# A change to a kernel

A Trainium2 kernel in raw Bass. Each change is traced through the code before it is run; then its result is given, and at the end why.

## The inputs

The reference program's inputs, by name, type and shape:

~~~text
x: float32 [16, 512, 128]
adj: float32 [512, 512]
L0_gnn_alpha_train: float32 [512]
L0_gnn_w: float32 [128, 128]
L0_gnn_d: float32 [128]
L0_gnn_fc_in_w: float32 [128, 128]
L0_gnn_fc_in_b: float32 [128]
L1_gnn_W1: float32 [128, 128]
L1_gnn_b1: float32 [128]
L1_gnn_W2: float32 [128, 128]
L1_gnn_b2: float32 [128]
~~~

## The kernel

This version passes the check below. Parts that the changes do not touch are left out, as marked.

~~~python
import math
import itertools
import numpy as np
import concourse.bass as bass
from concourse import mybir
from contextlib import ExitStack
F32 = mybir.dt.float32
ALU = mybir.AluOpType
ACT = mybir.ActivationFunctionType
AX = mybir.AxisListType
P = 128
N = 512
T = N // P
D = 128
B = 16
C = B * D
STEPS = 8
BINOMIAL = [[math.comb(n, i) for i in range(STEPS + 1)] for n in range(STEPS + 1)]
DT = 1.0 / STEPS
LEVELS = [4, 8, 16, 32, 64, 128, 256, 512]
PACKED = [b for b in LEVELS if b < P]
PRODUCTS_FROM = 32
NORMS_FROM = 390
EPS = 2.0 ** -24
LN_EPS = 1e-5
TINY = 1e-34
BIG = 1024.0
CHAIN = 8
PANEL = 16
SPARK = 1e-16
STEP3 = 3
EULER_GROUPS = 127
EULER_UNITS = 551
PARTS = 3
PIECES = 128
REPEATS = {4: 11, 3: 16, 2: 21}
DOT_WIDTH = 128
NORMS_AT_ONCE = 2
NEWTON = 5
SAFE = 2.0 ** -12
INV = 7
def shape_constants():
    p = np.arange(P)
    k = (np.arange(T)[None, :] * P + p[:, None])[:, :, None]
    c = np.arange(N)[None, None, :]
    q = np.arange(P)
    sib = np.zeros((P, INV, P))
    for s in range(INV):
        w = 1 << s
        sib[:, s] = (p[:, None] // (2 * w) == q[None] // (2 * w)) & (p[:, None] // w != q[None] // w)
    return {
        "c_ident": np.concatenate([np.eye(P), np.eye(P)[:, :1]], 1),
        "c_before": (c < k).reshape(P, T * N),
        "c_notafter": (BIG * (c <= k)).reshape(P, T * N),
        "c_iota": np.broadcast_to(np.arange(N)[None], (P, N)),
        "c_base": np.stack([(k[:, :, 0] // b) * b for b in LEVELS] +
                           [0.5 ** 0.5 * (k[:, :, 0] % b == b // 2 - 1) for b in LEVELS] +
                           [0.5 ** 0.5 * (k[:, :, 0] % b == b // 2) for b in LEVELS] +
                           [k[:, :, 0] % 2 == 0], 1).reshape(P, (3 * len(LEVELS) + 1) * T),
        "c_own": np.stack([(p[:, None] // b == q[None] // b) for b in PACKED + [2]], 1).reshape(P, (len(PACKED) + 1) * P),
        "c_lanes": np.concatenate([p[:, None] % b == np.arange(b)[None] for b in PACKED] +
                                  [np.arange(b)[None] < p[:, None] % b for b in PACKED] +
                                  [BIG * (np.arange(b)[None] <= p[:, None] % b) for b in PACKED], 1),
        "c_sib": sib.reshape(P, INV * P),
        "c_upper": (q[None] > p[:, None]),
        "c_lower": (q[None] < p[:, None]),
    }
class Chain:
    def __init__(self, eng, sem):
        self.eng, self.sem, self.n = eng, sem, 0
    def __call__(self, ins):
        self.post(ins)
        self.sync()
    def post(self, ins):
        ins.then_inc(self.sem, 1)
        self.n += 1
    def sync(self):
        self.eng.wait_ge(self.sem, self.n)
    def mark(self, ins):
        self.post(ins)
        return self.n
    def wait(self, number):
        self.eng.wait_ge(self.sem, number)
    def restart(self):
        self.sync()
        self.eng.sem_clear(self.sem)
        self.n = 0
def take(eng, sem):
    eng.wait_ge(sem, 1)
    eng.sem_clear(sem)
def wide(ap, n):
    return ap.unsqueeze(2).broadcast_to([ap.shape[0], ap.shape[1], n])
def eig_gnn(nc, x, adj, alpha, w, d, fcw, fcb, W1, b1, W2, b2, consts, out, stop=99):
    ctx = ExitStack()
    with ctx:
        def sb(name, shape):
            return ctx.enter_context(nc.sbuf_tensor(name, shape, F32))
        def sem(name):
            return ctx.enter_context(nc.semaphore(name))
        ps = [ctx.enter_context(nc.psum_tensor(f"ps{i}", [P, N], F32)) for i in range(8)]
        ident = sb("ident", [P, P + 1])
        big = sb("big", [P, 2 * PARTS * T * N // 2])
        iota = big[:, 5632:6144]
        G = sb("G", [P, STEPS, P])
        leafsel = big[:, 5120:5632]
        base4 = sb("base4", [P, 3 * len(LEVELS) + 1, T])
        own = sb("own", [P, len(PACKED) + 1, P])
        sib = sb("sib", [P, INV, P])
        upper = sb("upper", [P, P])
        lower = sb("lower", [P, P])
        before = sb("before", [P, T, N])
        notafter = sb("notafter", [P, T, N])
        ones = sb("ones", [P, P])
        xs = sb("xs", [P, T, C])
        h = sb("h", [P, T, C])
        hT = sb("hT", [P, B * N])
# ... lines 117 to 131 left out
        A = big[:, 0:2048].rearrange("p (t n) -> p t n", t=T)
        whole = big[:, 3072:5120].rearrange("p (t n) -> p t n", t=T)
        AsT = sb("AsT", [P, T, N])
        UR = sb("UR", [P, 2 * T * N])
        U = UR[:, 0:T * N].rearrange("p (t n) -> p t n", t=T)
# ... lines 137 to 190 left out
        w_ready = sem("w_ready")
        unit_q_ready = sem("unit_q_ready")
        pivot_y_ready = sem("pivot_y_ready")
# ... lines 194 to 305 left out
        split = ctx.enter_context(nc.sbuf_tensor("split", [P, 4, 2 * T], BF16))
# ... lines 307 to 323 left out
        NPART = 3
        m1w = m1[:, :, :].rearrange("p t n -> p (t n)")
        lnr = hT[:, 4 * N:4 * N + 6 * T * B].rearrange("p (q i) -> p q i", q=6)
        GROUPS = B // 4
        lnu = AsT[:, 0, 0:6 * GROUPS * T * 4].rearrange("p (q u b) -> p q u b", q=6, b=4)
        def back_unit(u):
            grp, m = u // T, u % T
            return grp, m, slice(grp * N, (grp + 1) * N)
        def back_units_at(n):
            grp, m = (n - 6) // 4, (n - 6) % 4
            return [grp * T + m] if n >= 6 and grp < GROUPS - 1 else []
        couplings4 = base4[:, len(LEVELS):2 * len(LEVELS), :]
        by_group = lambda v: v.rearrange("p (a b) -> p a b", a=T)
        reflectors_t = AsT
        WN, WNt, WB, WBt = (by_group(AsT[:, i, :]) for i in range(T))
        WX, WXt = by_group(leafsel[:, :]), by_group(eye[:, :, :].rearrange("p a b -> p (a b)"))
        WS1, WS2 = G[:, 0:T, :], G[:, T:2 * T, :]
        WX1, WX2 = (w.rearrange("p a b -> p (a b)") for w in (WS1, WS2))
        UT = junk_a[:, :]
        feat = [m3[:, 0, :], m3[:, 1, :]]
        hid = [m3[:, 2, :], m3[:, 3, :]]
        def windows(b):
            wl = max(b, P)
            return [(w, wl, range(w // P, (w + wl) // P)) for w in range(0, N, wl)]
        def window(b, j):
            wl = max(b, P)
            w0 = j * P // wl * wl
            return slice(w0, w0 + wl)
        NOTE = small[:, 23:24]
        S0, RN, Q, RQ, HK, RB, SG, GT, GZ, INVB, NINVB, U1, TMP, P0, BETAQ, RB0, HAL = (small[:, i:i + 1] for i in range(17))
        NA, CY = small[:, 44:49], small[:, 50:52]
        XN, N2, AL = (NA[:, i:i + 1] for i in (2, 3, 4))
        corr, y, z, ucN, tcol, y0, acorr, yq = (c4[:, i, :] for i in range(8))
        MB, MBS = small[:, 32:33], small[:, 34:36]
        scratch = [junk[:, :], eye[:, :, :].rearrange("p a b -> p (a b)"), leafsel[:, :], iota[:, :]]
        panel_rows = [junk_a[0:2 * PANEL, :], qrow[0:2 * PANEL, :]]
        in_halves = big[:, :].bitcast(BF16).rearrange("p (b q t n) -> p b q t n", b=2, q=PARTS, t=T)
        parts = [in_halves[:, i] for i in range(2)]
        narrow_mats = [own[:, i, :] for i in range(2)]
        own16 = own[:, 2, :].bitcast(BF16)
        ident16 = own16[:, 0:P]
        pairs16 = UR[:, :].bitcast(BF16).rearrange("p (t n s h) -> p t n s h", t=T, s=2, h=2)
        xsp = cw[:, 0:12].rearrange("p (t c) -> p t c", c=3)
        xsp16 = cw[:, 0:12].bitcast(BF16).rearrange("p (t c h) -> p t c h", c=3, h=2)
        pair_masks, xm2, tcol2 = (cw[:, 12 + 8 * i:20 + 8 * i].rearrange("p (t s) -> p t s", s=2) for i in range(3))
        xmn2, w2 = (cw[:, 40 + 8 * i:48 + 8 * i].rearrange("p (t s) -> p t s", s=2) for i in range(2))
        zw, unit_q, SPART = cw[:, 36:40], cw[:, 56:57], cw[:, 58:60]
        banks = [ps[0], ps[1], ps[5]]
        def tiles_on(k):
            return slice((k + 1) // P, T)
        def window_of(k):
            tp = (k + 1) // P
            return tp, T - tp, (k + 1) % P
        def panels():
            for kb in range(PANEL, N - 1, PANEL):
                tp, n_on, pp = window_of(kb)
                if kb + steps_of(n_on) < N - 1:
                    yield kb, tp, n_on
        def steps_of(n_on):
            return 5 + n_on if n_on > 1 else 4
        first_pair, current = [0] * N, [0] * N
        for i, (kb, tp, n_on) in enumerate(panels()):
            for k in range(kb + steps_of(n_on), N):
                first_pair[k], current[k] = kb, (i + 1) % 2
        panel_at = {kb: (i, tp, n_on) for i, (kb, tp, n_on) in enumerate(panels())}
        narrow_from = next(k for k in range(N) if window_of(k)[1] == 1)
        last_wide = max(kb for kb in panel_at if panel_at[kb][2] > 1)
        ready_number, copied_number, rest_number = {}, {}, {}
        for kb, (index, t0, n0) in panel_at.items():
            for step in range(steps_of(n0)):
                if step < 2 or step - 2 < n0:
                    ready_number[kb, step] = len(ready_number) + 1
                if n0 > 1 and 0 <= step - 5 < n0:
                    copied_number[kb, "second", step - 5] = len(copied_number) + 1
                if step in (1, 2):
                    copied_number[kb, "rows", step - 1] = len(copied_number) + 1
                if n0 > 1 and 0 <= step - 3 < n0:
                    copied_number[kb, "first", step - 3] = len(copied_number) + 1
                if n0 > 1 and 0 <= step - 5 < n0:
                    rest_number[kb, "third", step - 5] = len(rest_number) + 1
                if n0 > 1 and 0 <= step - 4 < n0:
                    rest_number[kb, "second", step - 4] = len(rest_number) + 1
        copied_before = {kb: copied_number[kb, "rows", 0] - 1 for kb in panel_at}
        def panel_stage(k):
            kb = k - k % PANEL
            if kb in panel_at and k - kb < steps_of(panel_at[kb][2]):
                return (kb, k - kb) + panel_at[kb]
            return None
        stored_t = list(itertools.accumulate(int(window_of(k)[1] > (1 if (k + 2) % P else 2)) for k in range(N - 1)))
        def column_of(k, tiles, s):
            return pairs[:, tiles, k, s]
        units_of, halves_of = [], []
        for k in range(N - 1):
            n_on, panel = window_of(k)[1], panel_stage(k)
            wanted = (0, 1, 0) if n_on == 4 or n_on == 3 and panel or n_on == 2 and k % 8 == 7 else (0, 1, 1) if n_on > 1 else (0, 0, 0)
            extra = (0, 0, 0) if n_on > 1 else (0, 1, 2)
            if k < 8:
                wanted, extra = (0, 0, 0), (0, 4, 0)
            left = EULER_UNITS - sum(sum(u) for u in units_of)
            if left < sum(wanted):
                wanted, extra = (0, 0, 0), (0, 1, 2)
            units_of.append(wanted)
            halves_of.append(extra)
        def euler_units(k):
            return units_of[k]
        SCALES_AT = NORMS_FROM + 2 * T * B // NORMS_AT_ONCE + 4
        LAST_SCALED = SCALES_AT + 4 + T * B // NORMS_AT_ONCE
        def norms_at(k, place):
            if NORMS_FROM <= k < SCALES_AT - 4 or SCALES_AT + 4 <= k < LAST_SCALED:
                return 1
            return int(k == SCALES_AT - 4 and place == 0)
        Mrow, AH = before, notafter
        Mt, M2t, M3t = AsT, m1, m2
        powers = [ident[:, 0:P]] + [h[:, (i // 4), 3 * N + (i % 4) * P:3 * N + (i % 4 + 1) * P] for i in range(STEPS)]
        ones_chain = h[:, 2, 3 * N:3 * N + 36].rearrange("p (t v) -> p t v", t=T)
        offset_cols, binomials, offsets = (h[:, 2, 3 * N + 40 + 12 * i:3 * N + 49 + 12 * i] for i in range(3))
        offset_rows = h[0:STEPS + 1, 2, 3 * N + P:3 * N + 2 * P]
        ones_rows = h[0:STEPS + 1, 3, 3 * N:4 * N]
        offset_field = sib[:, 0:T, :]
        terms = [G[:, i, :] for i in range(STEPS)] + [fcwT[:, :]]
        Zt = [[hT[:, (r * 4 + i) * N:(r * 4 + i + 1) * N] for i in range(4)] for r in range(STEP3)]
        middle = hT[:, 12 * N:16 * N].rearrange("p (t n) -> p t n", t=T)
        @block.sync
        def _(sp):
            sp.dma_start(m1[:, :, :], adj.rearrange("(j p) n -> p j n", p=P)).then_inc(adj_loaded, 16)
            sp.dma_start(ident[:, :], consts["c_ident"]).then_inc(tables_loaded, 16)
            sp.dma_start(lower[:, :], consts["c_lower"]).then_inc(tables_loaded, 16)
            sp.dma_start(al4[:, :], alpha.rearrange("(j p) -> p j", p=P), allow_slow_non_contiguous=True).then_inc(alpha_loaded, 16)
            for dst, src in ((dcol, d), (b1col, b1), (fcbcol, fcb)):
                sp.dma_start(dst[:, :], src.rearrange("(p o) -> p o", o=1)).then_inc(weights_loaded, 16)
            sp.dma_start(b2_r[:, :], b2.partition_broadcast(P)).then_inc(weights_loaded, 16)
            for dst, src in ((wmat, w), (fcw_s, fcw), (W1s, W1), (W2s, W2)):
                sp.dma_start(dst[:, :], src).then_inc(weights_loaded, 16)
            for j in range(T):
                sp.dma_start(xs[:, j, :].rearrange("p (b d) -> p b d", b=B),
                             x[:, j * P:(j + 1) * P, :].rearrange("b p d -> p b d")).then_inc(x_loaded, 16)
            sp.dma_start(base4[:, :, :], consts["c_base"].rearrange("p (a b) -> p a b", a=3 * len(LEVELS) + 1)).then_inc(masks_loaded, 16)
            sp.dma_start(upper[:, :], consts["c_upper"]).then_inc(masks_loaded, 16)
            sp.wait_ge(euler_stored, EULER_GROUPS)
            sp.dma_start(sib[:, :, :], consts["c_sib"].rearrange("p (a b) -> p a b", a=INV)).then_inc(masks_loaded, 16)
            sp.wait_ge(tridiagonal_ready, 1)
            sp.dma_start(own[:, :, :], consts["c_own"].rearrange("p (a b) -> p a b", a=len(PACKED) + 1)).then_inc(masks_loaded, 16)
            sp.wait_ge(x_normalised, T * B)
            sp.dma_start(lane_tables, consts["c_lanes"]).then_inc(lane_tables_loaded, 16)
            sp.dma_start(iota[:, :], consts["c_iota"]).then_inc(iota_loaded, 16)
            sp.wait_ge(diagonal_ready, 1)
            for dst, name in ((before[:, :, :], "c_before"), (notafter[:, :, :], "c_notafter")):
                sp.dma_start(dst, consts[name].rearrange("p (a b) -> p a b", a=T)).then_inc(late_tables_loaded, 16)
            if stop <= 4:
                sp.wait_ge(new_vectors_stored, len(LEVELS) + 1)
                return
            for u in range(GROUPS * T):
                grp, m, cols = back_unit(u)
                sp.wait_ge(result_ready, 4 * (u + 1))
                sp.dma_start(out[4 * grp:4 * grp + 4, m * P:(m + 1) * P, :].rearrange("b p d -> p b d"),
                             xs[:, m, cols].rearrange("p (b d) -> p b d", b=4)).then_inc(result_written, 16)
            sp.wait_ge(result_written, 16 * GROUPS * T)
        @block.tensor
        def _(pe):
            pe.wait_ge(ones_ready, 1)
            pe.wait_ge(adj_loaded, 16)
            for m in range(T):
                for j in range(T):
                    last = nc.tensor.matmul(ps[0][:, m:m + 1], m1[:, j, m * P:(m + 1) * P], ones[:, 0:1],
                                            start=(j == 0), stop=(j == T - 1))
            last.then_inc(column_sums_ready, 1)
            pe.wait_ge(tables_loaded, 16 * 2)
            for m in range(T):
                for j in range(T):
                    last = nc.tensor.transpose(ps[1 + m][:, j * P:(j + 1) * P], m1[:, j, m * P:(m + 1) * P],
                                               ident[:, 0:P])
                last.then_inc(adj_transposed, 1)
            def spread(bank, column, t=0):
                for j in range(t, T):
                    last = nc.tensor.transpose(bank[:, j * P:(j + 1) * P], column[:, j:j + 1].broadcast_to([P, P]),
                                               ident[:, 0:P])
                return last
            pe.wait_ge(inverse_roots_ready, 1)
            spread(ps[0], c4[:, 10, :]).then_inc(inverse_roots_row_ready, 1)
            def euler():
                n = 0
# ... lines 505 to 581 left out
                n += 1
                yield
                pe.wait_ge(x_loaded, 16 * T)
                for grp in range(4):
                    cols = slice(grp * N, (grp + 1) * N)
                    for i in range(4):
                        b = grp * 4 + i
                        pe.wait_ge(euler_stored, n - 1)
                        for j in range(T):
                            last = nc.tensor.transpose(ps[6 + n % 2][:, tile(j)], xs[:, j, b * D:(b + 1) * D], ident[:, 0:P])
                            if j == 1:
                                yield
                        last.then_inc(euler_ready, 1)
                        n += 1
                        yield
                        for mat in (Mt, M2t):
                            pe.wait_ge(euler_stored, n - 1)
                            for j in range(T):
                                last = nc.tensor.matmul(ps[6 + n % 2][:, :], xs[:, j, b * D:(b + 1) * D], mat[:, j, :],
                                                        start=(j == 0), stop=(j == T - 1))
                                if j < T - 1:
                                    yield
                            last.then_inc(euler_ready, 1)
                            n += 1
                            yield
                    if grp == 0:
                        pe.wait_ge(terms_ready, 1)
                    for third in (2, 1, 0):
                        for m in range(T):
                            pe.wait_ge(euler_stored, n if m == 0 else n - 1)
                            if third < 2:
                                for j in range(T):
                                    nc.tensor.matmul(ps[6 + n % 2][:, :], M3t[:, j, tile(m)], h[:, j, cols] if third else middle[:, j, :],
                                                     start=(j == 0), stop=False)
                                    yield
                            if third == 0:
                                nc.tensor.matmul(ps[6 + n % 2][:, :].rearrange("p (b d) -> p b d", b=4), ident[:, 0:P],
                                                 offset_field[:, m:m + 1, :].broadcast_to([P, 4, D]), start=False, stop=False)
                            for i in range(4):
                                for r in range(STEP3):
                                    last = nc.tensor.matmul(ps[6 + n % 2][:, tile(i)], Zt[r][i][:, tile(m)], terms[STEP3 * third + r],
                                                            start=(third == 2 and r == 0), stop=(r == STEP3 - 1 and (third == 2 or i == 3)))
                                if i < 3:
                                    yield
                            last.then_inc(euler_ready, 1)
                            n += 1
                            yield
            def reflected_product(k):
                tp, n_on, pp = window_of(k)
                if n_on >= 2:
                    pe.wait_ge(z_ready, 2 * k + 2)
                    nc.tensor.matmul(ps[4][:, 64:66], ones[:, :], SPART, start=True, stop=True).then_inc(s_ready, 1)
                else:
                    pe.wait_ge(zq_ready, k + 1)
                    nc.tensor.matmul(ps[4][:, 64:66], z[:, 0:1].broadcast_to([P, P]), flat[:, tp, 2 * k:2 * k + 4:3],
                                     start=True, stop=True).then_inc(s_ready, 1)
            def keep_clock(k, place):
                for _ in range(halves_of[k][place]):
                    nc.tensor.matmul(ps[0 if place == 1 else 2][:, 2 * P:4 * P].rearrange("p (a d) -> p a d", a=2), ident[:, 0:P],
                                     ident[:, 0:P].unsqueeze(1).broadcast_to([P, 2, P]), start=True, stop=True)
            state = euler()
            adds_done = 0
            for k in range(N - 1):
                tp, n_on, pp = window_of(k)
                first, npend = first_pair[k], k - first_pair[k]
                final = k == N - 2
                x_of = lambda j: pairs[:, j, k, 1:2]
                one = ident[:, pp:pp + 1]
                over = lambda col: col.broadcast_to([P, P])
                switched = k and current[k] != current[k - 1]
                def pivot_row():
                    if npend:
                        pe.wait_ge(r_ready, k)
                        repeats = DOT_WIDTH // (2 * npend)
                        nc.tensor.matmul(ps[4][:, P:P + 2 * npend * repeats].rearrange("p (r l) -> p r l", r=repeats), over(one),
                                         flat[:, tp, 2 * first:2 * k].unsqueeze(1).broadcast_to([P, repeats, 2 * npend]),
                                         start=True, stop=True).then_inc(pivot_row_ready, 1)
                def tile_product(m):
                    for j in range(tp, T):
                        for q in range(PARTS):
                            repeats = 1 if j == T - 1 and q == PARTS - 1 else REPEATS[n_on]
                            last = nc.tensor.matmul(ps[3][:, PIECES + 64 * m:PIECES + 64 * m + 3 * repeats].rearrange("p (r c) -> p r c", c=3),
                                                    parts[current[k]][:, q, j, m * P:(m + 1) * P],
                                                    xsp16[:, j:j + 1, :, 1].broadcast_to([P, repeats, 3]), start=(j == tp and q == 0),
                                                    stop=(j == T - 1 and q == PARTS - 1))
                    return last
                if k == narrow_from:
                    reflected_product(k - 1)
                pe.wait_ge(x_ready, k + 1)
                if k:
                    pe.wait_ge(u_ready, k)
                for j in range(tp, T):
                    width = DOT_WIDTH if j < T - 1 else 2 * npend + 3
                    last = nc.tensor.matmul(ps[2][:, 0:width], over(x_of(j)), flat[:, j, 2 * first:2 * first + width],
                                            start=(j == tp), stop=(j == T - 1))
                last.then_inc(dots_ready, 1)
                if n_on > 1:
                    pe.wait_ge(split_ready, k + 1)
                    pe.wait_ge(x_copied, k + 1)
                    if k == 0:
                        pe.wait_ge(part_stored, PARTS * T)
                    if switched:
                        pe.wait_ge(panel_rest, rest_number[first, "third", panel_at[first][2] - 1])
                    tile_product(tp)
                    if k:
                        reflected_product(k - 1)
                    for m in range(tp + 1, T - 1):
                        tile_product(m)
                    if n_on == T:
                        pivot_row()
                    tile_product(T - 1).then_inc(products_ready, 1)
                    if n_on < T:
                        pivot_row()
                else:
                    if k > narrow_from:
                        reflected_product(k - 1)
                    else:
                        pe.wait_ge(panel_copied, copied_number[last_wide, "first", panel_at[last_wide][2] - 1])
                    if not final:
                        if switched:
                            pe.wait_ge(panel_added, adds_done)
                        nc.tensor.matmul(ps[3][:, P:2 * P], narrow_mats[current[k]], over(x_of(tp)),
                                         start=True, stop=True).then_inc(y0_ready, 1)
                    pivot_row()
                for _ in range(euler_units(k)[1]):
                    next(state, None)
                keep_clock(k, 1)
                stage = panel_stage(k)
                if stage:
                    kb, step, index, t0, n0 = stage
                    cols = slice(t0 * P, N)
                    old, new = parts[index % 2], parts[(index + 1) % 2]
                    if step == 0:
                        if adds_done:
                            pe.wait_ge(panel_added, adds_done)
                        pe.wait_ge(r_ready, k)
                        if copied_before[kb]:
                            pe.wait_ge(panel_copied, copied_before[kb])
                        for j in range(t0, T):
                            last = nc.tensor.transpose(ps[5][0:2 * PANEL, j * P:(j + 1) * P],
                                                       flat[:, j, 2 * (kb - PANEL):2 * kb], ident[:, 0:P])
                        last.then_inc(panel_ready, 1)
                    if step == 1:
                        pe.wait_ge(panel_copied, copied_number[kb, "rows", 0])
                        nc.tensor.matmul(ps[5][0:2 * PANEL, cols], swap[:, :], panel_rows[0][:, cols],
                                         start=True, stop=True).then_inc(panel_ready, 1)
                    if n0 > 1:
                        if 0 <= step - 2 < n0:
                            i = step - 2
                            pe.wait_ge(panel_copied, copied_number[kb, "rows", 1])
                            if i > 2:
                                pe.wait_ge(panel_rest, rest_number[kb, "third", i - 3])
                            for q in range(PARTS):
                                nc.tensor.matmul(banks[i % 3][:, cols], ident16, old[:, q, t0 + i, cols],
                                                 start=(q == 0), stop=False)
                            nc.tensor.matmul(banks[i % 3][:, cols], panel_rows[0][:, (t0 + i) * P:(t0 + i + 1) * P],
                                             panel_rows[1][:, cols], start=False, stop=True).then_inc(panel_ready, 1)
                    elif step == 2:
                        pe.wait_ge(panel_copied, copied_number[kb, "rows", 1])
                        nc.tensor.matmul(ps[5][:, cols], panel_rows[0][:, cols], panel_rows[1][:, cols],
                                         start=True, stop=True).then_inc(panel_ready, 1)
# ... lines 743 to 770 left out
            def reflector_gram():
                pe.wait_ge(vectors_packed, T)
                for grp in range(T):
                    for j in range(T):
                        last = nc.tensor.matmul(ps[7][:, grp * P:(grp + 1) * P], U[:, j, grp * P:(grp + 1) * P],
                                                U[:, j, grp * P:(grp + 1) * P], start=(j == 0), stop=(j == T - 1))
                last.then_inc(gram_ready, 1)
# ... lines 778 to 822 left out
            def coupling_rows(li):
                b = LEVELS[li]
                pe.wait_ge(couplings_z_ready, li + 1)
                if b < P:
                    nw = T * b
                    nc.tensor.matmul(ps[0][:, 0:nw], own[:, li, :], own_rhs[:, 0:nw], start=True, stop=True)
                    nc.tensor.matmul(ps[1][:, 0:nw], own[:, li, :], own_rhs[:, nw:2 * nw],
                                     start=True, stop=True).then_inc(z_rows_ready, 1)
                else:
                    spread(ps[0], lam)
                    spread(ps[1], lanes[:, 0, :]).then_inc(z_rows_ready, 1)
            products = reflector_products()
            for li, b in enumerate(LEVELS):
# ... lines 836 to 845 left out
                else:
# ... lines 847 to 853 left out
                    for half in range(2):
                        for w0, wl, js in windows(b):
                            win = slice(w0, w0 + wl)
                            for part in range(NPART):
                                for j in js:
                                    last = nc.tensor.matmul(
                                        ps[2 + half][:, win],
                                        split[:, part, half * T + j:half * T + j + 1].broadcast_to([P, P]),
                                        perm16[:, j, win], start=(part == 0 and j == js[0]),
                                        stop=(part == NPART - 1 and j == js[-1]))
                        last.then_inc(sorted_rows_ready, 1)
                pe.wait_ge(new_vectors_stored, li + 1)
# ... lines 866 to 933 left out
            def back(u):
                grp, m, cols = back_unit(u)
                pe.wait_ge(mlp_stored, 4 * grp + 4)
                pe.wait_ge(vectors_t_stored, T)
                if u >= 2:
                    pe.wait_ge(back_stored, 4 * (u - 1))
                for j in range(T):
                    last = nc.tensor.matmul(ps[6 + u % 2][:, :], A[:, j, m * P:(m + 1) * P], h[:, j, cols],
                                            start=(j == 0), stop=(j == T - 1))
                last.then_inc(back_ready, 1)
# ... lines 944 to 979 left out
        def _(pool):
# ... lines 981 to 1023 left out
            def pair_mask(k):
                tp, n_on, pp = window_of(k)
                if pp < P - 1:
                    nc.gpsimd.tensor_copy(pair_masks[:, tp, :], lower[:, pp:pp + 2][:, ::-1]).then_inc(masks_ready, 1)
                else:
                    nc.gpsimd.tensor_copy(pair_masks[:, tp + 1, 0:1], lower[:, 0:1]).then_inc(masks_ready, 1)
            def unit_added(k):
                tp, n_on, pp = window_of(k)
                z(ts(U1, AL, erow[:, k:k + 1], GT, ALU.subtract, ALU.mult))
                ts(pairs[:, tp, k, 0:1], ident[:, pp:pp + 1], U1, pairs[:, tp, k, 0:1], ALU.mult, ALU.add).then_inc(u_ready, 1)
            z.sync()
            pair_mask(0)
            for k in range(N - 1):
# ... lines 1037 to 1064 left out
                elif k < N - 2:
# ... lines 1066 to 1070 left out
                    tt(BETAQ, erow[:, k:k + 1], RQ, ALU.mult).then_inc(bq_ready, 1)
                if k == 4 or k == 5 or k >= gains_from:
                    for _ in range(3 if k == 4 else 2):
                        next(setup, None)
# ... lines 1075 to 1099 left out
        def _(act):
# ... lines 1101 to 1212 left out
            def panel_copy(k, what):
# ... lines 1214 to 1225 left out
                if what == "first":
                    act.wait_ge(panel_ready, ready_number[kb, i + 2])
                    if kb == last_wide and i == n0 - 1:
                        nc.scalar.activation(narrow_mats[(index + 1) % 2], banks[i % 3][:, (T - 1) * P:N], ACT.Copy)
                else:
# ... lines 1231 to 1235 left out
            act.wait_ge(constants_ready, 1)
            for q in range(PARTS):
                for j in range(T):
                    act.wait_ge(rest_ready, q * T + j + 1)
                    nc.scalar.activation(parts[0][:, q, j, :], whole[:, j, :], ACT.Copy).then_inc(part_stored, 1)
            act.wait_ge(part_stored, PARTS * T)
            for k in range(N - 1):
                tp, n_on, pp = window_of(k)
# ... lines 1244 to 1253 left out
                if n_on > 1:
                    if k and current[k] != current[k - 1]:
                        act.wait_ge(panel_rest, rest_number[first, "third", panel_at[first][2] - 1])
                    if k:
# ... lines 1258 to 1270 left out
                if final:
                    nc.scalar.activation(pairs[:, tp, N - 1, 0:1], ident[:, 0:1], ACT.Copy, scale=0.0).then_inc(unit_cleared, 1)
                if k and window_of(k - 1)[0] != tp:
                    nc.scalar.activation(pairs[:, tp - 1, k, 0:1], ident[:, 0:1], ACT.Copy, scale=0.0)
                if not final:
# ... lines 1276 to 1282 left out
                        def scaled_units():
                            act.wait_ge(invb_ready, k + 1)
                            act.wait_ge(masks_ready, k + 1)
                            nc.scalar.activation(MBS, pair_masks[:, tp + special, :], ACT.Copy, scale=NINVB).then_inc(mb_ready, 1)
# ... lines 1287 to 1319 left out
            L = lambda i: lanes[:, i, :]
# ... lines 1321 to 1365 left out
            for li, b in enumerate(LEVELS):
# ... lines 1367 to 1374 left out
                for n in range(NEWTON + 1):
                    act.wait_ge(discriminant_ready, li * (NEWTON + 1) + n + 1)
                    nc.scalar.activation(lanes[:, 43, :], lanes[:, 42, :], ACT.Sqrt).then_inc(discriminant_root_ready, 1)
                    if PRODUCTS_FROM <= b < N:
                        next(copies, None)
                    if li == 0 and n == 2:
                        act.wait_ge(gram_ready, 1)
                        nc.scalar.activation(AsT[:, 2, :], ps[7][:, :],
                                             ACT.Copy).then_inc(gram_stored, 1)
                    if li == 1 and n == 0:
                        act.wait_ge(gram_diagonal_ready, 1)
                        for grp in range(T):
# ... lines 1387 to 1404 left out
            def unit_squares(u):
                grp, m, cols = back_unit(u)
                act.wait_ge(means_ready, u + 1)
                for i in range(4):
                    mine = slice(m * C + grp * N + i * D, m * C + grp * N + (i + 1) * D)
                    nc.scalar.activation(m1w[:, m * N + i * D:m * N + (i + 1) * D], hT[:, mine], ACT.Square, bias=lnu[:, 1, u, i:i + 1],
                                         accum_out=lnu[:, 2, u, i:i + 1]).then_inc(unit_squares_ready, 1)
            def unit_deviation(u):
                act.wait_ge(unit_variances_ready, u + 1)
                nc.scalar.activation(lnu[:, 4, u, :], lnu[:, 3, u, :], ACT.Sqrt).then_inc(unit_deviations_ready, 1)
# ... lines 1415 to 1433 left out
        def _(dve):
# ... lines 1435 to 1486 left out
            nc.vector.memset(NOTE, 0.0).then_inc(x_ready, 1)
            for q in range(PARTS - 1):
                for j in range(T):
                    dve.wait_ge(part_stored, q * T + j + 1)
                    tt(whole[:, j, :], whole[:, j, :], parts[0][:, q, j, :], ALU.subtract).then_inc(rest_ready, 1)
            def products(tiles, n_on, first, npend, bank, space):
                width = 2 * npend + 3
                swapped = bank[:, 0:2 * npend].rearrange("p (l s) -> p l s", s=2)[:, :, ::-1]
                mine = space[:, 0:n_on * width].rearrange("p (t l) -> p t l", t=n_on)
                return h_.mark(tt(mine[:, :, 0:2 * npend].rearrange("p t (l s) -> p t l s", s=2), pairs[:, tiles, first:first + npend, :],
                                  swapped.unsqueeze(1).broadcast_to([P, n_on, npend, 2]), ALU.mult))
            def summed(out, n_on, npend, space):
                width = 2 * npend + 3
                return nc.vector.tensor_reduce(out, space[:, 0:n_on * width].rearrange("p (t l) -> p t l", t=n_on), AX.X, ALU.add)
            def narrow_sum(out, first, npend, bank, space):
                swapped = bank[:, 0:2 * npend].rearrange("p (l s) -> p l s", s=2)[:, :, ::-1]
                return h_.mark(stt(out=space[:, 0:2 * npend].rearrange("p (l s) -> p l s", s=2),
                                   in0=pairs[:, T - 1, first:first + npend, :], scalar=1.0, in1=swapped,
                                   op0=ALU.mult, op1=ALU.mult, accum_out=out[:, 0:1]))
            def next_column(k):
                first, npend = first_pair[k], k - first_pair[k]
                dve.wait_ge(pivot_row_ready, k)
                h_.wait(narrow_sum(acorr, first, npend, ps[4][:, P:2 * P], am[:, 216:432]))
                at = k + 1 - (T - 1) * P
                return tt(AH[:, T - 1:T, k], narrow_mats[current[k]][:, at:at + 1], acorr[:, 0:1], ALU.add)
            def next_reflected(k):
                tp, n_on, pp = window_of(k)
                on, here = slice(tp, T), slice(0, n_on)
                dve.wait_ge(yq_ready, k + 1)
                dve.wait_ge(bq_ready, k + 1)
                stt(out=z[:, 0:1] if n_on == 1 else zw[:, here], in0=AH[:, on, k], scalar=BETAQ, in1=yq[:, here],
                    op0=ALU.mult, op1=ALU.subtract).then_inc(zq_ready, 1)
            def reflected_dot(k):
                tp, n_on, pp = window_of(k)
                on = slice(tp, T)
                if n_on > 1:
                    dve.wait_ge(zq_ready, k + 1)
                    dve.wait_ge(u_ready, k + 1)
                    stt(out=am[:, 508:508 + n_on], in0=zw[:, 0:n_on], scalar=1.0, in1=column_of(k, on, 0),
                        op0=ALU.mult, op1=ALU.mult, accum_out=SPART[:, 0:1]).then_inc(z_ready, 1)
                    now, n_now, _ = window_of(k + 1)
                    stt(out=am[:, 516:516 + n_now], in0=zw[:, now - tp:n_on], scalar=1.0, in1=column_of(k + 1, slice(now, T), 1),
                        op0=ALU.mult, op1=ALU.mult, accum_out=SPART[:, 1:2]).then_inc(z_ready, 1)
            state = {"added": 0}
            def half_dot(k):
                dve.wait_ge(s_ready, k)
                return h_.mark(ts(HK, ps[4][:, 64:65], RQ, -0.5, ALU.mult, ALU.mult))
            def inverse_root(k):
                dve.wait_ge(root_ready, 2 * k + 1)
                return h_.mark(nc.vector.reciprocal(RB0, S0))
            def reflected_pair(k, npend, has_hk):
                tb, nb, _ = window_of(k - 1)
                h_.wait(has_hk)
                has_fix = h_.mark(stt(out=ps[2][:, 2 * npend - 1:2 * npend], in0=NA[:, 0:1], scalar=HK,
                                      in1=ps[4][:, 65:66], op0=ALU.mult, op1=ALU.add))
                stt(out=column_of(k - 1, slice(tb, T), 1), in0=column_of(k - 1, slice(tb, T), 0), scalar=HK,
                    in1=zw[:, 0:nb] if nb > 1 else z[:, 0:1],
                    op0=ALU.mult, op1=ALU.add).then_inc(r_ready, 1)
                return has_fix
            def panel_rests(k):
                stage = panel_stage(k)
                if not stage:
                    return
                kb, step, index, t0, n0 = stage
                cols, new = slice(t0 * P, N), parts[(index + 1) % 2]
                for what, i in (("third", step - 5), ("second", step - 4)):
                    if (kb, what, i) in rest_number:
                        before = "first" if what == "second" else "second"
                        dve.wait_ge(panel_copied, copied_number[kb, before, i])
                        tt(banks[i % 3][:, cols] if what == "second" else new[:, 2, t0 + i, cols], banks[i % 3][:, cols],
                           new[:, 0 if what == "second" else 1, t0 + i, cols], ALU.subtract).then_inc(panel_rest, 1)
            def own_column(k):
                tp, n_on, pp = window_of(k)
                first, npend = first_pair[k], k - first_pair[k]
                on = slice(tp, T)
                if npend:
                    dve.wait_ge(pivot_row_ready, k)
                    h_.wait(products(on, n_on, first, npend, ps[4][:, P:2 * P], am[:, 216:432]))
                dve.wait_ge(column_parts_ready, k + 1)
                h_(summed(AH[:, on, k], n_on, npend, am[:, 216:432]))
# ... lines 1567 to 1626 left out
            def narrow_column(k):
# ... lines 1628 to 1637 left out
                stage = panel_stage(k)
                if stage and stage[1] == 3:
                    kb, step, index, t0, n0 = stage
                    dve.wait_ge(panel_ready, ready_number[kb, 2])
# ... lines 1642 to 1709 left out
            L = lambda i: lanes[:, i, :]
# ... lines 1711 to 1743 left out
            def magnitude(out, x):
                return nc.vector.scalar_tensor_tensor(out=out, in0=x, scalar=-1.0, in1=x, op0=ALU.mult, op1=ALU.max)
# ... lines 1746 to 1749 left out
            def taken_of(dst, rows_, table, scratch):
                g(tt(scratch, rows_, table, ALU.mult))
                g(nc.vector.tensor_reduce(dst, scratch, AX.X, ALU.add))
            def own_value(dst, src):
                for j in range(T):
                    g.post(stt(out=junk[:, j * P:(j + 1) * P], in0=src[:, j * P:(j + 1) * P], scalar=1.0,
                               in1=ident[:, 0:P], op0=ALU.mult, op1=ALU.mult, accum_out=dst[:, j:j + 1]))
                g.sync()
            ae2 = am[:, 0:N]
            ORG = small[:, 20:21]
# ... lines 1760 to 1811 left out
            def gram_diagonal():
                dve.wait_ge(gram_stored, 1)
                for grp in range(T):
                    g.post(stt(out=junk[:, grp * P:(grp + 1) * P], in0=WB[:, grp, :], scalar=1.0, in1=ident[:, 0:P],
                               op0=ALU.mult, op1=ALU.mult, accum_out=dg4[:, grp:grp + 1]))
                g.sync()
                g(ts(iv4, dg4, 0.0, None, ALU.is_equal))
                g(stt(out=iv4, in0=dg4, scalar=0.5, in1=iv4, op0=ALU.mult, op1=ALU.add))
                nc.vector.reciprocal(iv4, iv4).then_inc(gram_diagonal_ready, 1)
# ... lines 1821 to 1823 left out
            def couplings_out(li):
                b = LEVELS[li]
                if b < P:
                    nw, z4 = T * b, L(0)
                    lanes_of = lambda i: own_rhs[:, i * nw:(i + 1) * nw].rearrange("p (t c) -> p t c", t=T)
                    table = sel[li].unsqueeze(1).broadcast_to([P, T, b])
                    g.post(tt(lanes_of(0), table, wide(lam[:, :], b), ALU.mult))
                    g(tt(lanes_of(1), table, wide(z4, b), ALU.mult))
                nc.vector.tensor_copy(small[:, 62:63], ones[:, 0:1]).then_inc(couplings_z_ready, 1)
            def spread_out(matrix, lanes_in, li):
                b = lanes_in.shape[2]
                shape = [P, T, P // b, b]
                return (tt(matrix[:, 0:T * P].rearrange("p (t q c) -> p t q c", t=T, c=b), lanes_in.unsqueeze(2).broadcast_to(shape),
                     own[:, li, :].rearrange("p (q c) -> p q c", c=b).unsqueeze(1).broadcast_to(shape), ALU.mult))
            CHANGED = small[:, 28:29]
            changed = dve.alloc_register("changed")
            for li, b in enumerate(LEVELS):
# ... lines 1841 to 1944 left out
                def close_pairs(which, d_before, z_before):
                    g.post(tt(t1, ds, d_before, ALU.subtract))
                    g(tt(t2, z2, z_before, ALU.add))
                    g.post(tt(t1, t1, t1, ALU.mult))
                    g(tt(t2, t2, t2, ALU.mult))
                    g.post(tt(t1, t1, z2, ALU.mult))
                    g(tt(each(t2), each(t2), wide(tol2, b), ALU.mult))
                    g(tt(t1, t1, z_before, ALU.mult))
                    g(tt(t1, t1, t2, ALU.is_le))
                    g(tt(which, t1, pv, ALU.mult))
                def rotate_pairs():
                    g.post(nc.vector.tensor_tensor_scan(zz, fl, z2, 0.0, ALU.mult, ALU.add))
                    g(nc.vector.tensor_tensor_scan(w, fl, zd, 0.0, ALU.mult, ALU.add))
                    g(nc.vector.reciprocal(rz, zz))
                    g(tt(t1, w, rz, ALU.mult))
                    g(tt(t1, t1, ds, ALU.subtract))
                    g(tt(t1, t1, fl, ALU.mult))
                    g(tt(dp, t1, ds, ALU.add))
                    close_pairs(newfl, before_of(12), before_of(4))
                    g(tt(t1, newfl, fl, ALU.not_equal))
                    g(nc.vector.tensor_reduce(CHANGED, t1, AX.X, ALU.max))
# ... lines 1966 to 2067 left out
                def shifted(origin):
                    g(stt(out=far, in0=nact, scalar=-BIG / 3, in1=origin, op0=ALU.mult, op1=ALU.add))
                    if packed:
                        g(tt(Dm, each(dall), wide(far, b), ALU.subtract))
                        g(tt(Dm, Dm, each(pen), ALU.add))
                        return
                    for j in range(T):
                        win = window(b, j)
                        g.post(stt(out=Dm[:, j, :], in0=dall[:, win], scalar=far[:, j:j + 1], in1=pen[:, win],
                                   op0=ALU.subtract, op1=ALU.add))
                    g.sync()
# ... lines 2079 to 2141 left out
                def moved(at, roots):
                    dve.wait_ge(discriminant_root_ready, roots)
                    g(tt(x1, slp, root, ALU.add))
                    g(ts(x1, x1, TINY, None, ALU.max))
                    g(nc.vector.reciprocal(x1, x1))
                    g(tt(x1, val, x1, ALU.mult))
                    g(stt(out=x1, in0=x1, scalar=-2.0, in1=at, op0=ALU.mult, op1=ALU.add))
# ... lines 2149 to 2170 left out
                for n in range(NEWTON):
# ... lines 2172 to 2176 left out
                    g.post(tt(cut_l, lo, npos, ALU.add))
                    if li == 0 and n == 3:
                        gram_diagonal()
                    moved(t4, roots_so_far + n + 2)
# ... lines 2181 to 2230 left out
            def back_sums(u):
                grp, m, cols = back_unit(u)
                dve.wait_ge(back_ready, u + 1)
                for i in range(4):
                    mine = slice(grp * N + i * D, grp * N + (i + 1) * D)
                    stt(out=hT[:, m * C + mine.start:m * C + mine.stop], in0=ps[6 + u % 2][:, i * D:(i + 1) * D], scalar=1.0,
                        in1=xs[:, m, mine], op0=ALU.mult, op1=ALU.add, accum_out=lnu[:, 0, u, i:i + 1]).then_inc(back_stored, 1)
                dve.wait_ge(back_stored, 4 * (u + 1))
                ts(lnu[:, 1, u, :], lnu[:, 0, u, :], -1.0 / D, None, ALU.mult).then_inc(means_ready, 1)
            def unit_variance(u):
                dve.wait_ge(unit_squares_ready, 4 * (u + 1))
                ts(lnu[:, 3, u, :], lnu[:, 2, u, :], 1.0 / D, LN_EPS, ALU.mult, ALU.add).then_inc(unit_variances_ready, 1)
            dve.wait_ge(x_normalised, T * B)
            w_ = Chain(dve, back_chain)
            def unit_result(u):
                grp, m, cols = back_unit(u)
                dve.wait_ge(unit_deviations_ready, u + 1)
                dve.wait_ge(means_ready, u + 1)
                w_(nc.vector.reciprocal(lnu[:, 5, u, :], lnu[:, 4, u, :]))
                for i in range(4):
                    mine = slice(grp * N + i * D, grp * N + (i + 1) * D)
                    ts(xs[:, m, mine], hT[:, m * C + mine.start:m * C + mine.stop], lnu[:, 1, u, i:i + 1], lnu[:, 5, u, i:i + 1],
                       ALU.add, ALU.mult).then_inc(result_ready, 1)
            def back_step(u):
                back_sums(u)
                if u >= 1:
                    unit_variance(u - 1)
                if u >= 2:
                    unit_result(u - 2)
# ... lines 2260 to 2277 left out
_INS = ["x", "adj", "L0_gnn_alpha_train", "L0_gnn_w", "L0_gnn_d", "L0_gnn_fc_in_w", "L0_gnn_fc_in_b",
        "L1_gnn_W1", "L1_gnn_b1", "L1_gnn_W2", "L1_gnn_b2"]
STOP = 99
def kernel(**inputs):
# ... lines 2282 to 2285 left out
    for name in _INS:
        a = np.ascontiguousarray(inputs[name])
        arrays[f"in_{name}"] = a
        args.append(nc.dram_tensor(f"in_{name}", a.shape, mybir.dt.from_np(a.dtype), kind="ExternalInput").ap())
    for name, table in shape_constants().items():
        a = np.ascontiguousarray(table, dtype=np.float32)
        arrays[name] = a
        consts[name] = nc.dram_tensor(name, a.shape, F32, kind="ExternalInput").ap()
    out = nc.dram_tensor("out_0", (B, N, D), F32, kind="ExternalOutput").ap()
# ... lines 2295 to 2298 left out
~~~

## The check

Each version is built for the chip and then run in the instruction-level simulator with its race detector on. The run must end, and the outputs must be finite and agree with the reference within bounds. A version can fail by a data race, a semaphore race, a deadlock, NaN or inf, wrong values, a read of memory that it has not written, or a refusal by the build. The simulator fills memory that was never written with NaN and refuses most reads of bytes that still belong to an earlier tile.

## Change 1, to the kernel above

~~~diff
--- before.py
+++ after.py
@@ -33,7 +33,7 @@
 EULER_UNITS = 551
 PARTS = 3
 PIECES = 128
-REPEATS = {4: 11, 3: 16, 2: 21}
+REPEATS = 21
 DOT_WIDTH = 128
 NORMS_AT_ONCE = 2
 NEWTON = 5
@@ -415,13 +415,13 @@
         units_of, halves_of = [], []
         for k in range(N - 1):
             n_on, panel = window_of(k)[1], panel_stage(k)
-            wanted = (0, 1, 0) if n_on == 4 or n_on == 3 and panel or n_on == 2 and k % 8 == 7 else (0, 1, 1) if n_on > 1 else (0, 0, 0)
+            wanted = (0, 0, 0) if n_on == 1 else (0, 0, 1) if n_on == 4 or n_on == 3 and panel else (0, 1, 1)
             extra = (0, 0, 0) if n_on > 1 else (0, 1, 2)
             if k < 8:
                 wanted, extra = (0, 0, 0), (0, 4, 0)
             left = EULER_UNITS - sum(sum(u) for u in units_of)
             if left < sum(wanted):
-                wanted, extra = (0, 0, 0), (0, 1, 2)
+                wanted, extra = (0, 0, 0), (0, 3, 0) if n_on > 1 else (0, 1, 2)
             units_of.append(wanted)
             halves_of.append(extra)
         def euler_units(k):
@@ -659,7 +659,7 @@
                 def tile_product(m):
                     for j in range(tp, T):
                         for q in range(PARTS):
-                            repeats = 1 if j == T - 1 and q == PARTS - 1 else REPEATS[n_on]
+                            repeats = 1 if j == T - 1 and q == PARTS - 1 else REPEATS
                             last = nc.tensor.matmul(ps[3][:, PIECES + 64 * m:PIECES + 64 * m + 3 * repeats].rearrange("p (r c) -> p r c", c=3),
                                                     parts[current[k]][:, q, j, m * P:(m + 1) * P],
                                                     xsp16[:, j:j + 1, :, 1].broadcast_to([P, repeats, 3]), start=(j == tp and q == 0),
~~~

### Trace

1. The hunks in order.
   - `REPEATS` goes from {4: 11, 3: 16, 2: 21} to 21. It sets the moving width of `tile_product` into ps[3].
   - `wanted` alters `units_of`: n_on 4, and n_on 3 with a panel, go from (0,1,0) to (0,0,1). n_on 2 with k%8==7 goes from (0,1,0) to (0,1,1). This touches ps[6], ps[7], euler_ready and euler_stored.
   - The fallback `extra` for n_on > 1 becomes (0,3,0), which `keep_clock` writes to ps[0].
   - The use of `REPEATS[n_on]` becomes `REPEATS`.

2. Widths in ps[3]. The slice is `PIECES + 64 * m` to that plus 3*21 = 63. m=0 gives 128..190, m=1 gives 192..254, m=3 gives 320..382. Each stays below its neighbour's start and within 512 columns. `broadcast_to([P, repeats, 3])` is [P,21,3] and matches the rearranged output. Both sides are scalars now, so no dictionary lookup is left in the printed use.

3. Does the accumulation remain right? For n_on=4, m=0, start is set at j=0, q=0 over 63 columns. Ten further matmuls add 63 columns, and the last (j=3, q=2) adds 3. Columns 0..2 of the slot receive all 12 terms, and the others lack one. n_on=2 already had this form with 21. The Trainium skill's PSUM page says a start clears the bits of the whole bank, not the data. Slots of other m are complete when m's start comes, since tile products run one after another, so their sums survive. The reader is the ACT copy that waits for `products_ready`, in left-out lines.

4. Could the wider write hit a reader? The writes at step k follow `pe.wait_ge(x_ready, k + 1)` and `split_ready`, as the narrower ones did, and lie in the same bank. Bank conflicts go by bank and quadrant, so width adds no new pair. The narrow use `ps[3][:, P:2 * P]` begins at k=383, on the same engine.

5. Do the units still sum to 551? n_on is 4 for k 0..126, 3 for 127..254, 2 for 255..382. Old: k 8..126 gives 119. n_on 3 has 64 panel steps (kb 128..240, eight each) and 64 others, 64+128 = 192. n_on 2 has 16 steps of one and 112 of two, 240. The sum is 551.
   New: 119 + 192 = 311, leaving 240, which two per step uses exactly for k 255..374. At k=375 `left` is 0 < 2, so the fallback applies for k 375..382. No unit is lost and none is left over. With n_on=1 the sum wanted is 0, and 0 < 0 is false, so (0,1,2) remains.

6. Does the fallback's ps[0] write meet a panel access? `banks[0]` is ps[0]. The last wide panel is kb=368, with 7 steps, 368..374. Its "third" for i=0 reads ps[0] at k=373 on DVE, after the "second" copy by ACT. At k=375 `current` changes (368+7), so PE passes `pe.wait_ge(panel_rest, rest_number[first, "third", ...n0-1])`, the i=1 number, before the tile products. Place 1 comes after that. ps[0] is then free of readers. k 376..382 have no panel, and the step at 384 uses ps[5] in its narrow form. The operands, ident against a broadcast [P,2,P] into 256 fp32 columns, are the form that k<8 uses.

7. Does moving a unit to place 2 leave a wait unmet? The place 2 call lies in left-out lines 743 to 770, and the ACT stores of euler groups are left out too. What prints is that n_on 3 without a panel and most n_on 2 steps already issue a unit there, panel steps of n_on 2 included. At n_on 4 the unit merely moves later inside its step. A store that required it in mid-step would close a circle with PE; the printed lines show no such store.

8. Is progress ever ahead of what euler needs? `terms_ready` comes after 71+40 = 111 units (each group is 40+80 units, 4*120 = 480, 551-480 = 71), near k=119, where the pace is unchanged. From k=255 the pace gains one unit per eight steps. Group 3 begins at unit 431, k=315 rather than about 319. Its store overwrites `powers` in h, which served terms finished by k≈119.
   Two units per step finish at most one of these printed groups, since the smallest takes two. `euler_stored` waits still guard ps[6] and ps[7]. `sp.wait_ge(euler_stored, EULER_GROUPS)` is met a little earlier, after the same 127 groups.

9. Weighing: widths fit, the unit total closes, and ps[0] is ordered. The riskiest new access is the clock matmul into ps[0] at k=375, closed by the `panel_rest` wait. The remaining doubt is a circular wait around place 2 at n_on 4 and in panel steps, in unseen lines. The forecast is a pass.

Verdict before the run: it passes the check (chance of passing: 80 in 100).

### Result

The version passed the check.

## Why change 1 passed

A near version failed with a data race:

~~~text
PsumBankConflict: PSUM bank conflict (core 0): DVE READ(ps2) and the earlier PE WRITE(ps2) both use PSUM bank 2, partitions 0-31, and nothing orders them: the earlier instruction is PE instruction #15129 and engine DVE is only synchronized with PE instructions through #15126.
Prior Instruction I-19301 :  PE Matmult out=[dt.float32@ps2_set+256:[[512, 128], [1, 256]]] in=[dt.float32@ident_set:[[129, 128], [0, 2], [1, 128]], dt.float32@ident_set:[[129, 128], [1, 128]]] start_tensor_calc=True stop_tensor_calc=True tile_size=(128, 128) tile_position=(0, 0) 
[cut]
~~~

From that version to this one:

~~~diff
--- before.py
+++ after.py
@@ -422,5 +422,5 @@
             left = EULER_UNITS - sum(sum(u) for u in units_of)
             if left < sum(wanted):
-                wanted, extra = (0, 0, 0), (0, 1, 2)
+                wanted, extra = (0, 0, 0), (0, 3, 0) if n_on > 1 else (0, 1, 2)
             units_of.append(wanted)
             halves_of.append(extra)
~~~

The easiest place to break was the end of the two-tile part. By the recount, 119 + 192 = 311 units are gone after k=254. Two per step then use the other 240 by k=374, so k=375 to 382 reach `if left < sum(wanted):` with n_on 2. The passing kernel spends its last two units at k=382, so its fallback never applied to n_on > 1.

The near version kept `(0, 1, 2)` there. `keep_clock(k, 2)` then issues two matmuls through `ps[0 if place == 1 else 2]`. The message's write is that form: `ps2_set+256`, 256 columns, both inputs from ident. The message's DVE instruction reads ps[2], the bank in which PE puts the dots, and DVE was synchronised with PE only through #15126 while the write is #15129. The message names bank 2, partitions 0-31, as unordered. The exact DVE reader is not printed; it is likely the read of ps[2] that waits for `pivot_y_ready`, in the left-out lines of the DVE block.

`(0, 3, 0) if n_on > 1` leaves place 2 with zero matmuls and puts three in ps[0]. The last wide panel's ps[0] use ended at k=373, and at k=375 PE passes the `panel_rest` wait for the later i=1 "third" before that clock. The rule of ordering by bank and quadrant comes from the message and the Trainium skill's PSUM page.

On a chip. No chip run of this version is shown, and a pass in the simulator leaves that open.

The trace in hindsight. Step 5 found the eight fallback steps and step 6 ordered their ps[0] matmuls; together they decided the forecast. The counts hold on recount: 551 units, 311 before k=255, fallback for k 375..382, 40+80 units per group. A gap remains: the trace never says that the old `extra` would have sent two matmuls to ps[2] in these steps, the risk the near run exposes. Step 7 rested on left-out lines, and step 8's claim that `powers` is spent by k≈119 rested partly on them; the pass settles the circular-wait doubt for the simulator only.

To carry over. When a schedule of filler work is rebalanced, count the steps in which a fallback branch becomes reachable for the first time, and check each PSUM bank its filler writes against reads and writes by other engines in those steps.
